# SBUF placement of the split (hi/lo) matmul operands in the key/value, attention and output stages

A Trainium2 kernel in raw Bass, reviewed for correctness before it was run.

## The reference

~~~python
import numpy as np
import jax
import jax.numpy as jnp
def _softmax(x, axis=-1):
    return jax.nn.softmax(x, axis=axis)
def _gelu(x):
    return jax.nn.gelu(x, approximate=True)
def _silu(x):
    return jax.nn.silu(x)
def _sigmoid(x):
    return jax.nn.sigmoid(x)
def _layernorm(x, axis=-1, eps=1e-05):
    m = jnp.mean(x, axis=axis, keepdims=True)
    v = jnp.var(x, axis=axis, keepdims=True)
    return (x - m) / jnp.sqrt(v + eps)
def _scatter_add(tgt, idx, src, axis=0):
    return tgt.at[idx].add(src)
def _segment_sum(src, seg, n):
    return jax.ops.segment_sum(src, seg, n)
kernel_name = 'mk_decoder_postln_d1_seqx_r8_9d1c9c'
def setup_inputs(seed: int=0):
    np.random.seed(seed)
    _w = jnp.asarray
    def _rec_inputs():
        import jax
        import jax.numpy as jnp
        _rk = jax.random.key(seed)
        x = -0.0002928 + 1 * jax.random.normal(jax.random.fold_in(_rk, 1), (4, 256, 512), jnp.float32)
        _lenS = 256 - jax.random.randint(jax.random.fold_in(_rk, 7), (4,), 0, max(1, 256 // 4) + 1, jnp.int32)
        _lenS2 = 1601 - jax.random.randint(jax.random.fold_in(_rk, 8), (4,), 0, max(1, 1601 // 4) + 1, jnp.int32)
        _ctx_4096P = jax.random.normal(jax.random.fold_in(_rk, 11), (4, 16, 512), jnp.float32)
        _ctx_4096c = jax.random.dirichlet(jax.random.fold_in(_rk, 511), 0.3 * jnp.ones((16,), jnp.float32), (4, 1601))
        _ctx_4096t = jnp.einsum('bsk,bkd->bsd', _ctx_4096c, _ctx_4096P)
        _ctx_4096t = _ctx_4096t * jax.lax.rsqrt(jnp.mean(jnp.square(_ctx_4096t)) + 1e-12) * 0.953939
        ctx_4096 = -2.8382e-05 + 0.999851 * (_ctx_4096t + 0.3 * jax.random.normal(jax.random.fold_in(_rk, 611), (4, 1601, 512), jnp.float32))
        _validS = jnp.arange(256)[None, :] < _lenS[:, None]
        _validS2 = jnp.arange(1601)[None, :] < _lenS2[:, None]
        _causal = jnp.tril(jnp.ones((256, 256), dtype=bool))
        mask_1x1xSxS2_ff0 = jnp.where(jnp.ones((1, 1, 256, 1601), dtype=bool), 0.0, -1000000000.0).astype(jnp.float32)
        return (x, ctx_4096, mask_1x1xSxS2_ff0)
    x, ctx_4096, mask_1x1xSxS2_ff0 = _rec_inputs()
    def _L0_attn_setup():
        import jax, jax.numpy as jnp
        import numpy as np
        K_FACTOR = 0.5
        key = jax.random.key(seed)
        k1, k2, k3, k4 = jax.random.split(key, 4)
        B, S, H, I = (1, 256, 512, 1376)
        x = jax.random.normal(k1, (B, S, H), dtype=jnp.float32)
        w_gate = jax.random.normal(k2, (I, H), dtype=jnp.float32) * 0.02
        w_up = jax.random.normal(k3, (I, H), dtype=jnp.float32) * 0.02
        w_down = jax.random.normal(k4, (H, I), dtype=jnp.float32) * 0.02
        return {'x': x, 'w_gate': w_gate, 'w_up': w_up, 'w_down': w_down}
    _L0_attn_all = _L0_attn_setup()
    _L0_attn_in = {k: v for k, v in _L0_attn_all.items() if k in ('w_gate', 'w_up', 'w_down')}
    del _L0_attn_all
    def _L0_xattn_setup():
        import jax, jax.numpy as jnp
        import numpy as np
        B, Q, K, D = (1, 128, 6404, 512)
        H, KVH, HD = (32, 8, 128)
        GROUPS = H // KVH
        EPS = 1e-05
        def _rmsnorm(x, w):
            xf = x.astype(jnp.float32)
            var = jnp.mean(xf * xf, axis=-1, keepdims=True)
            return (xf * jax.lax.rsqrt(var + EPS)).astype(x.dtype) * w
        key = jax.random.key(seed)
        ks = jax.random.split(key, 8)
        s = 0.02
        return {'hidden_states': jax.random.normal(ks[0], (B, Q, D), jnp.float32), 'cross_attention_states': jax.random.normal(ks[1], (B, K, D), jnp.float32), 'attention_mask': jnp.zeros((B, 1, Q, K), jnp.float32), 'Wq': jax.random.normal(ks[2], (H * HD, D), jnp.float32) * s, 'Wk': jax.random.normal(ks[3], (KVH * HD, D), jnp.float32) * s, 'Wv': jax.random.normal(ks[4], (KVH * HD, D), jnp.float32) * s, 'Wo': jax.random.normal(ks[5], (D, H * HD), jnp.float32) * s, 'q_norm_w': jnp.ones((HD,), jnp.float32), 'k_norm_w': jnp.ones((HD,), jnp.float32)}
    _L0_xattn_all = _L0_xattn_setup()
    _L0_xattn_in = {k: v for k, v in _L0_xattn_all.items() if k in ('Wq', 'Wk', 'Wv', 'Wo', 'q_norm_w', 'k_norm_w')}
    del _L0_xattn_all
    def _L0_ffn_setup():
        import jax, jax.numpy as jnp
        import numpy as np
        R = 16
        LORA_ALPHA = 16
        SCALING = LORA_ALPHA / R
        key = jax.random.key(seed)
        kx, kr, ka = jax.random.split(key, 3)
        B, S, D, DO, E = (4, 256, 512, 512, 8)
        x = jax.random.normal(kx, (B, S, D), dtype=jnp.float32)
        bound_r = 1.0 / np.sqrt(D)
        route_w = jax.random.uniform(kr, (E, D), jnp.float32, -bound_r, bound_r)
        bound_a = 1.0 / np.sqrt(D)
        A = jax.random.uniform(ka, (E, R, D), jnp.float32, -bound_a, bound_a)
        kb = jax.random.fold_in(key, 7)
        Bw = jax.random.normal(kb, (E, DO, R), dtype=jnp.float32) * 0.02
        return {'x': x, 'route_w': route_w, 'A': A, 'Bw': Bw}
    _L0_ffn_all = _L0_ffn_setup()
    _L0_ffn_in = {k: v for k, v in _L0_ffn_all.items() if k in ('route_w', 'A', 'Bw')}
    del _L0_ffn_all
    return {'x': x, 'ctx_4096': ctx_4096, 'mask_1x1xSxS2_ff0': mask_1x1xSxS2_ff0, 'L0_attn_w_gate': _L0_attn_in['w_gate'], 'L0_attn_w_up': _L0_attn_in['w_up'], 'L0_attn_w_down': _L0_attn_in['w_down'], 'L0_xattn_Wq': _L0_xattn_in['Wq'], 'L0_xattn_Wk': _L0_xattn_in['Wk'], 'L0_xattn_Wv': _L0_xattn_in['Wv'], 'L0_xattn_Wo': _L0_xattn_in['Wo'], 'L0_xattn_q_norm_w': _L0_xattn_in['q_norm_w'], 'L0_xattn_k_norm_w': _L0_xattn_in['k_norm_w'], 'L0_ffn_route_w': _L0_ffn_in['route_w'], 'L0_ffn_A': _L0_ffn_in['A'], 'L0_ffn_Bw': _L0_ffn_in['Bw']}
def reference(x, ctx_4096, mask_1x1xSxS2_ff0, L0_attn_w_gate, L0_attn_w_up, L0_attn_w_down, L0_xattn_Wq, L0_xattn_Wk, L0_xattn_Wv, L0_xattn_Wo, L0_xattn_q_norm_w, L0_xattn_k_norm_w, L0_ffn_route_w, L0_ffn_A, L0_ffn_Bw):
    import jax
    import jax.numpy as jnp
    def _L0_attn_ref(x, w_gate, w_up, w_down):
        import jax, jax.numpy as jnp
        import numpy as np
        K_FACTOR = 0.5
        s = jax.nn.silu(jnp.einsum('bsh,ih->bsi', x, w_gate))
        B, S, I = s.shape
        k = int(K_FACTOR * I)
        _, idx = jax.lax.top_k(-jnp.abs(s), k)
        flat = s.reshape(B * S, I)
        rows = jnp.arange(B * S)[:, None]
        flat = flat.at[rows, idx.reshape(B * S, k)].set(0.0)
        s = flat.reshape(B, S, I)
        s = s * jnp.einsum('bsh,ih->bsi', x, w_up)
        return jnp.einsum('bsi,hi->bsh', s, w_down)
    def _L0_xattn_ref(hidden_states, cross_attention_states, attention_mask, Wq, Wk, Wv, Wo, q_norm_w, k_norm_w):
        import jax, jax.numpy as jnp
        import numpy as np
        B, Q, K, D = (1, 128, 6404, 512)
        H, KVH, HD = (32, 8, 128)
        GROUPS = H // KVH
        EPS = 1e-05
        def _rmsnorm(x, w):
            xf = x.astype(jnp.float32)
            var = jnp.mean(xf * xf, axis=-1, keepdims=True)
            return (xf * jax.lax.rsqrt(var + EPS)).astype(x.dtype) * w
        bsz, q_len, _ = hidden_states.shape
        kv_len = cross_attention_states.shape[1]
        q = (hidden_states @ Wq.T).reshape(bsz, q_len, H, HD).transpose(0, 2, 1, 3)
        k = (cross_attention_states @ Wk.T).reshape(bsz, kv_len, KVH, HD).transpose(0, 2, 1, 3)
        v = (cross_attention_states @ Wv.T).reshape(bsz, kv_len, KVH, HD).transpose(0, 2, 1, 3)
        q = _rmsnorm(q, q_norm_w)
        k = jnp.repeat(k, GROUPS, axis=1)
        v = jnp.repeat(v, GROUPS, axis=1)
        k = _rmsnorm(k, k_norm_w)
        scale = 1.0 / np.sqrt(HD)
        scores = jnp.einsum('bhqd,bhkd->bhqk', q, k) * scale
        scores = scores + attention_mask[:, :, :, :kv_len]
        probs = jax.nn.softmax(scores.astype(jnp.float32), axis=-1).astype(q.dtype)
        out = jnp.einsum('bhqk,bhkd->bhqd', probs, v)
        out = out.transpose(0, 2, 1, 3).reshape(bsz, q_len, H * HD)
        return out @ Wo.T
    def _L0_ffn_ref(x, route_w, A, Bw):
        import jax, jax.numpy as jnp
        import numpy as np
        R = 16
        LORA_ALPHA = 16
        SCALING = LORA_ALPHA / R
        logits = jnp.einsum('bsd,ed->bse', x, route_w)
        topk_v, topk_idx = jax.lax.top_k(logits, 1)
        E = logits.shape[-1]
        route_weight = jax.nn.one_hot(topk_idx[..., 0], E, dtype=logits.dtype) * topk_v
        h = jnp.einsum('bsd,erd->bser', x, A)
        wh = route_weight[..., None] * h
        out = jnp.einsum('bser,eor->bso', wh, Bw) * SCALING
        return out
    x = _layernorm(x + _L0_attn_ref(x, L0_attn_w_gate, L0_attn_w_up, L0_attn_w_down), axis=-1)
    x = _layernorm(x + _L0_xattn_ref(x, ctx_4096, mask_1x1xSxS2_ff0, L0_xattn_Wq, L0_xattn_Wk, L0_xattn_Wv, L0_xattn_Wo, L0_xattn_q_norm_w, L0_xattn_k_norm_w), axis=-1)
    x = _layernorm(x + _L0_ffn_ref(x, L0_ffn_route_w, L0_ffn_A, L0_ffn_Bw), axis=-1)
    return x
_drawn_inputs = setup_inputs
def setup_inputs(seed=0):
    import zlib
    import numpy as np
    out = dict(_drawn_inputs(seed))
    spreads = {'L0_xattn_q_norm_w': (1.0, 0.6), 'L0_xattn_k_norm_w': (1.0, 0.6)}
    factors = {}
    for name, (base, spread) in spreads.items():
        noise = np.random.default_rng([zlib.crc32(name.encode()), seed]).standard_normal(out[name].shape)
        drawn = base * np.exp(spread * noise) if base else spread * noise
        out[name] = jnp.asarray(drawn.astype(out[name].dtype))
    for name, factor in factors.items():
        out[name] = (out[name] * factor).astype(out[name].dtype)
    return out
~~~

## The kernel before

This version passed the check below.

Parts that the change does not touch are left out, as marked.

~~~python
from contextlib import ExitStack
from dataclasses import dataclass
import concourse.bass as bass
from concourse import mybir
from concourse.alu_op_type import AluOpType as ALU
ACT = mybir.ActivationFunctionType
F32 = mybir.dt.float32
BF16 = mybir.dt.bfloat16
F32R = mybir.dt.float32r
U32 = mybir.dt.uint32
P = 128
B, S, D = 4, 256, 512
KV = 1601
I = 1376
H, G, HD = 32, 8, 128
E, R = 8, 16
T = B * S
TT = T // P
CT = D // P
NK = B * KV
DROP = I // 2
EPS = 1e-5
GW = 512
GB = (I + GW - 1) // GW
IP = (I + P - 1) // P * P
IC = (I + P - 1) // P
IR = I - (IC - 1) * P
KT = (NK + P - 1) // P
LAST_KEY = NK - P
SBUF_START = 16512
AT_IDENT = 0
AT_RAW = 128
AT_ABS = 5760
AT_R0 = 16768
AT_R1 = 28032
AT_C = 39296
AT_X = 43904
AT_S = 46976
AT_P = 49728
AT_SMALL = 52480
AT_END = 53208
def cols(ap, width=P):
    return ap.rearrange("(c p) n -> p c n", p=width)
AHEAD = 32
# ... lines 45 to 67 left out
class Chip:
    def __init__(self, nc, ctx):
        self.nc, self.ctx, self.sems, self.small_at = nc, ctx, {}, AT_SMALL
        self.psum = ctx.enter_context(nc.psum_tensor("banks", [P, 8, 512], F32))
# ... lines 72 to 74 left out
    def sem(self, name):
        if name not in self.sems:
            self.sems[name] = self.ctx.enter_context(self.nc.semaphore(name))
        return self.sems[name]
    def at(self, name, shape, place, dt=F32):
        return self.nc.alloc_sbuf_tensor_at(name, shape, dt, offset=SBUF_START + 4 * place)
    def small(self, name, shape, dt=F32):
        n = 1
        for x in shape[1:]:
            n *= x
        place = self.small_at
        self.small_at += (n + 7) // 8 * 8
        assert self.small_at <= AT_END
        return self.at(name, shape, place, dt)
@dataclass
class Stage:
# ... lines 91 to 100 left out
def gate_and_up(chip, abs_s, xT, WgT, WuT, pS, keys):
    sem, psum, raw = chip.sem, chip.psum, chip.raw
    RAW = 4
    w_raw = raw[:, 0:RAW * I].rearrange("p (r n) -> p r n", r=RAW)
    w_hi = [chip.at(f"w_hi{m}", [P, CT, IP], place, F32R) for m, place in enumerate((AT_R0, AT_R1))]
    w_lo = [chip.at(f"w_lo{m}", [P, CT, IP], place + CT * IP, F32R) for m, place in enumerate((AT_R0, AT_R1))]
    x_raw = chip.at("x_raw", [P, 2, CT, P], AT_X)
    x_hi = chip.at("x_hi", [P, 2, CT, P], AT_X + 2 * D, F32R)
# ... lines 109 to 158 left out
    def scalar(act):
# ... lines 160 to 167 left out
        for n in range(2 * CT):
            act.wait_ge(w_in[n % RAW], 16 * (n // RAW + 1))
            act.copy(w_hi[n // CT][:, n % CT, 0:I], w_raw[:, n % RAW, :]).then_inc(w_hi_done, 1)
            if n == 0:
                split_x(0, 0, 0)
# ... lines 173 to 179 left out
    def vector(dve):
        for n in range(2 * CT):
            dve.wait_ge(w_hi_done, n + 1)
            dve.tensor_tensor(w_lo[n // CT][:, n % CT, 0:I], w_raw[:, n % RAW, :],
                              w_hi[n // CT][:, n % CT, 0:I].bitcast(F32), ALU.subtract).then_inc(w_lo_done, 1)
        def absolute(t, s):
            dve.wait_ge(s_done, done(t))
# ... lines 187 to 191 left out
            dve.tensor_tensor(p_sb[:, s], u_ps, s_sb[:, s], ALU.mult).then_inc(p_done, 1)
        with dve.Fori(0, TT // 2 - 1) as i:
            for s in range(2):
                absolute(2 * i + s, s)
                gate(2 * i + s, s, i)
        absolute(TT - 2, 0)
        gate(TT - 2, 0, TT // 2 - 1)
        absolute(TT - 1, 1)
        keys.early["split_key_weights"](dve)
        gate(TT - 1, 1, TT // 2 - 1)
    def tensor(pe):
        with pe.Fori(0, TT // 2) as i:
            for s in range(2):
                t = 2 * i + s
                pe.wait_ge(x_lo_done, done(t))
                for m, free, ready in ((0, s_done, g_done), (1, p_done, u_done)):
                    pe.wait_ge(free, done(t - 1))
                    for c in range(CT):
                        pe.wait_ge(w_lo_done, CT * m + c + 1)
                        for b in range(GB):
                            w = slice(b * GW, min((b + 1) * GW, I))
                            last = product(pe, (g_ps, u_ps)[m][:, w], x_hi[:, s, c], x_lo[:, s, c],
                                           w_hi[m][:, c, w], w_lo[m][:, c, w], c == 0, c == CT - 1)
                    last.then_inc(ready, 1)
    def open_counts(eng, which):
        if which == "sync":
            begin_dma(eng, *x_in, *p_out)
        if which == "gpsimd":
            begin(eng, x_lo_done)
        if which == "scalar":
            begin(eng, x_hi_done, s_done)
        if which == "vector":
            begin(eng, p_done, abs_done)
        if which == "tensor":
            begin(eng, g_done, u_done)
    return Stage(sync, gpsimd, scalar, vector, tensor, {"open": open_counts})
def key_banks(chip, s):
    return chip.psum[:, 2 * s:2 * s + 2, :].rearrange("p b n -> p (b n)")
def transpose_keys(pe, chip, k_sb, first, s):
    banks = key_banks(chip, s % 3)
    pe.wait_ge(chip.sem("k_sb_done"), done(first + s))
    for g in range(G):
        last = pe.transpose(banks[:, g * P:(g + 1) * P], k_sb[:, g * HD:(g + 1) * HD], chip.ident)
    last.then_inc(chip.sem("kT_done"), 1)
def wait_keys_stored(eng, chip):
    for s in range(2):
        eng.wait_ge(chip.sem(f"v_out{s}"), landed((KT - 1 - s) // 2))
        eng.wait_ge(chip.sem(f"kT_out{s}"), landed((KT - 1 - s) // 2))
def keys_and_values(chip, abs_s, k_sb, WkT, WvT, ctxT, kS, vS, down):
    sem, psum = chip.sem, chip.psum
    N = G * HD
    NB = N // 512
    RING = 3
    STEPS = KT // RING - 1
    assert KT == RING * (STEPS + 1)
    CHUNKS = 2 * NB * CT
    SLOTS = IC - 1
    raw = chip.raw.rearrange("p (r n) -> p r n", r=IC)
    w_raw, first_c = raw[:, 0:SLOTS], raw[:, SLOTS].rearrange("p (c n) -> p c n", c=CT)
    sources = (WkT, WvT)
    w_hi = [chip.at(f"kvw_hi{m}", [P, NB, CT, 512], place, F32R) for m, place in enumerate((AT_R0, AT_R1))]
    w_lo = [chip.at(f"kvw_lo{m}", [P, NB, CT, 512], place + NB * CT * 512, F32R)
            for m, place in enumerate((AT_R0, AT_R1))]
    TAIL = 2 * NB * CT * 512
    flags = chip.at("flags", [P, 2, I], AT_R0 + TAIL, BF16)
    order = chip.at("order", [P, I], AT_R0 + TAIL + I)
    c_raw = chip.at("c_raw", [P, RING, CT, P], AT_C)
    HI_AT, LO_AT = (5, 6, 3), (7, 8, 4)
    c_hi = [chip.at(f"c_hi{s}", [P, CT, P], AT_C + 512 * HI_AT[s], F32R) for s in range(RING)]
    c_lo = [chip.at(f"c_lo{s}", [P, CT, P], AT_C + 512 * LO_AT[s], F32R) for s in range(RING)]
    square = chip.at("square", [P, N], AT_X)
    v_sb = chip.at("v_sb", [P, 2, N], AT_S)
    kT_sb = chip.at("kT_sb", [P, 2, N], AT_P)
    ssq = chip.small("ssq", [P, RING, G])
    var = chip.small("var", [P, RING, G])
    rstd = chip.small("rstd", [P, RING, G])
    bit = chip.small("bit", [P, TT], U32)
    cand = chip.small("cand", [P, TT], U32)
    less = chip.small("less", [P, TT])
    below = chip.small("below", [P, TT], U32)
    thr = chip.small("thr", [P, TT], U32)
    n_less = chip.small("n_less", [P, TT])
    need = chip.small("need", [P, TT])
    equal = flags[:, 0]
    w_in = [sem(f"kvw_in{s}") for s in range(SLOTS)]
    w_hi_done, w_lo_done = sem("kvw_hi_done"), sem("kvw_lo_done")
    c_in = [sem(f"c_in{s}") for s in range(RING)]
    c_hi_done, c_lo_done = sem("c_hi_done"), sem("c_lo_done")
    k_done, v_done, kT_done = sem("k_done"), sem("v_done"), sem("kT_done")
    ssq_done, var_done, rstd_done = sem("ssq_done"), sem("var_done"), sem("rstd_done")
    k_sb_done, v_sb_done, kT_sb_done = sem("k_sb_done"), sem("v_sb_done"), sem("kT_sb_done")
    v_half, v_half_sb = sem("v_half"), sem("v_half_sb")
    v_out = [sem(f"v_out{s}") for s in range(2)]
    kT_out = [sem(f"kT_out{s}") for s in range(2)]
    chain = sem("bit_chain")
    pool_passed, dve_passed, sp_passed = sem("pool_passed_k"), sem("dve_passed_k"), sem("sp_passed_k")
    def k_banks(s):
        return key_banks(chip, s)
    v_bank = NB * RING
    v_ps = psum[:, v_bank:v_bank + NB, :].rearrange("p b n -> p (b n)")
    BODY = 2 * RING
    TRIPS = STEPS // 2
    LAST = KT - 1
    def tiles(eng, step, trips=TRIPS, stop=KT):
        with eng.Fori(0, trips) as i:
            for s in range(BODY):
                step(i, s)
        for t in range(BODY * trips, stop):
            step(t // BODY, t % BODY)
    def fresh(i, s):
        t = BODY * i + s
        return (LAST_KEY, KT * P - NK) if isinstance(i, int) and t == LAST else (t * P, 0)
    def is_tile(i, s):
        return not isinstance(i, int) or BODY * i + s < KT
    def c_source(i, s):
        return first_c if isinstance(i, int) and BODY * i + s == 0 else c_raw[:, s % RING]
    def load_w(sp, n):
        j = n % (CHUNKS // 2) // CT
        sp.dma_start(w_raw[:, n % SLOTS], cols(sources[n // (CHUNKS // 2)])[:, n % CT, j * 512:(j + 1) * 512]
                     ).then_inc(w_in[n % SLOTS], 16)
    def load_c(sp, i, s):
        sp.wait_ge(c_lo_done, done(BODY * i + s - RING))
        sp.dma_start(c_raw[:, s % RING], cols(ctxT)[:, :, bass.ds(fresh(i, s)[0], P)]).then_inc(c_in[s % RING], 16)
    def first_loads(sp):
        sp.dma_start(first_c, cols(ctxT)[:, :, 0:P]).then_inc(c_in[0], 16)
        for n in range(SLOTS):
            load_w(sp, n)
    def loads(sp):
        for t in range(1, RING):
            load_c(sp, 0, t)
# ... lines 322 to 344 left out
    def gpsimd(pool):
        def split_c(i, s):
            pool.wait_ge(c_hi_done, done(BODY * i + s))
            pool.tensor_tensor(c_lo[s % RING][:], c_source(i, s), c_hi[s % RING][:].bitcast(F32),
                               ALU.subtract).then_inc(c_lo_done, 1)
        def step(i, s):
# ... lines 351 to 362 left out
    def scalar(act):
        def split_c(i, s):
            act.wait_ge(c_in[s % RING], landed(2 * i + s // RING))
            act.wait_ge(v_done, done(BODY * i + s - RING))
            act.copy(c_hi[s % RING][:], c_source(i, s)).then_inc(c_hi_done, 1)
        split_c(0, 0)
        for n in range(CHUNKS):
# ... lines 370 to 376 left out
            m, j = n // (CHUNKS // 2), n % (CHUNKS // 2) // CT
            act.copy(w_hi[m][:, j, n % CT], w_raw[:, n % SLOTS]).then_inc(w_hi_done, 1)
        def squares(i, s):
            t = BODY * i + s
# ... lines 381 to 414 left out
    def split_weights(dve, chunks):
        for n in chunks:
            m, j = n // (CHUNKS // 2), n % (CHUNKS // 2) // CT
            dve.wait_ge(w_hi_done, n + 1)
            dve.tensor_tensor(w_lo[m][:, j, n % CT], w_raw[:, n % SLOTS], w_hi[m][:, j, n % CT].bitcast(F32),
                              ALU.subtract).then_inc(w_lo_done, 1)
    def vector(dve):
# ... lines 422 to 493 left out
    def tensor(pe):
        def project(i, s, which, out, blocks=range(NB), first=False):
            for j in blocks:
                for c in range(CT):
                    if first:
                        pe.wait_ge(w_lo_done, CT * (NB * which + j) + c + 1)
                    last = product(pe, out[:, j * 512:(j + 1) * 512], c_hi[s % RING][:, c], c_lo[s % RING][:, c],
                                   w_hi[which][:, j, c], w_lo[which][:, j, c], c == 0, c == CT - 1)
            return last
        def keys(i, s, first=False):
            pe.wait_ge(c_lo_done, done(BODY * i + s))
            pe.wait_ge(kT_sb_done, done(BODY * i + s - RING))
            project(i, s, 0, k_banks(s % RING), range(NB), first).then_inc(k_done, 1)
        def values(i, s, first=False):
            pe.wait_ge(v_sb_done, done(BODY * i + s - 1))
            project(i, s, 1, v_ps, range(NB), first).then_inc(v_done, 1)
        def step(i, s):
            keys(i, s + 1)
# ... lines 512 to 525 left out
        down.early["transpose_gates"](pe, 0, 0)
        project(i, s, 1, v_ps, range(1, NB)).then_inc(v_done, 1)
    def open_counts(eng, which):
        if which == "sync":
# ... lines 530 to 541 left out
def down_and_norm(chip, keep, x1T_hi, x1T_lo, x, WdT, pS, x1S, k_sb, queries):
    sem, psum, ident = chip.sem, chip.psum, chip.ident
    w_raw = chip.raw.rearrange("p (c n) -> p c n", c=IC)
    w_hi = chip.at("wd_hi", [P, IC, D], AT_R0, F32R)
    w_lo = chip.at("wd_lo", [P, IC, D], AT_R0 + IC * D, F32R)
    GN = IC * P
    hT_hi = [chip.at(f"hT_hi{s}", [P, GN], AT_C + GN * s, F32R) for s in range(2)]
    hT_lo = [chip.at(f"hT_lo{s}", [P, GN], AT_C + GN * (2 + s), F32R) for s in range(2)]
    p_sb = chip.at("pd_sb", [P, 2, GN], AT_R1 + 2 * CT * T)
    x_sb = chip.at("xd_sb", [P, 2, D], AT_X + 2 * 1024)
    y_sb = chip.at("yd_sb", [P, 2, D], AT_SMALL - 2 * D)
# ... lines 553 to 573 left out
    FIRST, LAST = 1, TT - 4
# ... lines 575 to 620 left out
    def gpsimd(pool):
# ... lines 622 to 627 left out
        for n in range(1, IC, 2):
            pool.wait_ge(w_hi_done, n + 1)
            pool.tensor_tensor(w_lo[0:rows(n), n], w_raw[0:rows(n), n], w_hi[0:rows(n), n].bitcast(F32), ALU.subtract
                               ).then_inc(w_odd, 1)
        def step(i, m):
# ... lines 633 to 636 left out
    def split_w(act, tiles):
        for n in tiles:
            if n == 0:
                act.wait_ge(w_in, 32)
            act.copy(w_hi[0:rows(n), n], w_raw[0:rows(n), n]).then_inc(w_hi_done, 1)
    def split_gates_hi(act, i, m):
        act.wait_ge(hT_done, done(2 * i + m))
# ... lines 644 to 669 left out
    def split_w_rest(dve, n):
        dve.wait_ge(w_hi_done, n + 1)
        dve.tensor_tensor(w_lo[0:rows(n), n], w_raw[0:rows(n), n], w_hi[0:rows(n), n].bitcast(F32), ALU.subtract
                          ).then_inc(w_even, 1)
    def vector(dve):
# ... lines 675 to 697 left out
        split_w_rest(dve, 2)
        dve.memset(w_hi[IR:P, IC - 1, :].bitcast(F32), 0.0).then_inc(w_pads, 1)
        dve.memset(w_lo[IR:P, IC - 1, :].bitcast(F32), 0.0).then_inc(w_pads, 1)
        split_w_rest(dve, 4)
# ... lines 702 to 735 left out
    def tensor(pe):
        def down(i, m, tiles):
            for c in tiles:
# ... lines 739 to 745 left out
                k = slice(c * P, (c + 1) * P)
                last = product(pe, y_ps(m % 2), hT_hi[m % 2][:, k], hT_lo[m % 2][:, k], w_hi[:, c], w_lo[:, c],
                               c == 0, c == IC - 1)
                if c == IC - 1:
# ... lines 750 to 794 left out
def queries(chip, x1T_hi, x1T_lo, WqT, qn, kn, qS, attention):
    sem, psum, ident = chip.sem, chip.psum, chip.ident
    HG = H // G
    W = HG * HD
    BODY = 2 * TT
    TRIPS = G // 2
    LAG = 3
    w_raw = chip.raw[:, 0:2 * CT * W].rearrange("p (r c n) -> p r c n", r=2, c=CT)
    SLOT = ((AT_S, AT_S + CT * W), (AT_R0, AT_R0 + CT * W))
    w_hi = [chip.at(f"wq_hi{r}", [P, CT, W], SLOT[r][0], F32R) for r in range(2)]
    w_lo = [chip.at(f"wq_lo{r}", [P, CT, W], SLOT[r][1], F32R) for r in range(2)]
    square = chip.at("square_q", [P, 2, W], AT_R0 + 2 * CT * W)
    q_sb = chip.at("q_sb", [P, 4, W], AT_R0 + 2 * CT * W + 2 * W)
    qT_sb = chip.at("qT_sb", [P, 4, W], AT_R0 + 2 * CT * W + 6 * W)
    wn = chip.small("wn", [P, 2])
    w_qk = chip.small("w_qk", [P, 1])
# ... lines 811 to 876 left out
    def split_hi(act, i, r, c):
        act.wait_ge(w_in[r], landed(i))
        act.wait_ge(q_done, done(BODY * i + TT * (r + 1) - 1 - BODY))
        act.copy(w_hi[r][:, c], w_raw[:, r, c]).then_inc(w_hi_done, 1)
    def squares(act, i, s):
        n = BODY * i + s
# ... lines 883 to 903 left out
    def split_lo(dve, i, r, c):
        dve.wait_ge(w_hi_done, done(CT * (2 * i + r) + c))
        dve.tensor_tensor(w_lo[r][:, c], w_raw[:, r, c], w_hi[r][:, c].bitcast(F32), ALU.subtract
                          ).then_inc(w_lo_done, 1)
    def split_first_lo(dve):
# ... lines 909 to 937 left out
    def project(pe, i, s):
# ... lines 939 to 941 left out
        for c in range(CT):
            if t == 0:
                pe.wait_ge(w_lo_done, done(CT * (2 * i + r) + c))
            at = slice(t * P, (t + 1) * P)
            last = product(pe, psum[:, bank(i, s)], x1T_hi[:, c, at], x1T_lo[:, c, at], w_hi[r][:, c], w_lo[r][:, c],
                           c == 0, c == CT - 1)
        last.then_inc(q_done, 1)
    def tensor(pe):
        def step(i, s):
            ahead = upcoming(i, s)
            if ahead is not None:
                project(pe, i, ahead)
            pe.wait_ge(q_sb_done, done(BODY * i + s))
            for h in range(HG):
                last = pe.transpose(psum[:, bank(i, s), h * P:(h + 1) * P], q_sb[:, s % 4, h * HD:(h + 1) * HD], ident)
            last.then_inc(qT_done, 1)
            if last_trip(i):
                attention.early["tensor"](pe, s - TT)
        project(pe, 0, 2)
        pe.wait_ge(sem("x1T_lo_done"), done(TT - 1))
        steps(pe, step)
    def open_counts(eng, which):
        if which == "sync":
            begin_dma(eng, *w_in, *qT_out)
        if which == "gpsimd":
            begin(eng, var_done, rstd_done)
        if which == "scalar":
            begin(eng, w_hi_done, ssq_done)
        if which == "vector":
            begin(eng, w_lo_done, q_sb_done, qT_sb_done)
        if which == "tensor":
            begin(eng, q_done, qT_done)
    return Stage(sync, gpsimd, scalar, vector, tensor, {
        "open": open_counts, "first_loads": first_loads, "norm_weights": norm_weights, "project": project,
        "split_first_hi": split_first_hi, "split_first_lo": split_first_lo, "squares": squares})
def attention(chip, mask, qS, kS, vS, oS, output):
    sem, psum, ident, raw = chip.sem, chip.psum, chip.ident, chip.raw
    ITEMS = B * G
    UNITS = 2 * ITEMS
    QT = 4
    QW = QT * P
    SB, SW = 4, 402
    KP = SB * SW
    PP = (KV + P - 1) // P * P
    NT = (KV + P - 1) // P
    KR = KV - (NT - 1) * P
    LAG = 3
    TB = 3
    RING = 4
    BODY = 4
    TRIPS = UNITS // BODY
    AT = {0: 1, 2: 2, 5: 3, 10: 0}
    INVERT_AT = {0: 0, 3: 1, 5: 2, 8: 3}
    BY_VECTOR = sorted((at + 1 + LAG) % NT for at in AT)
    BY_SCALAR = [kt for kt in range(NT) if kt not in BY_VECTOR]
    assert NT * BODY % RING == 0 and KP >= KV + KV % 2
    ends = [0, KP, KP + NT * HD, KP + NT * HD + 2 * QW]
    k_raw, v_raw, q_raw = (raw[:, a:b] for a, b in zip(ends, ends[1:]))
    minus_mask = chip.at("minus_mask", [P, S // P, KP], AT_ABS)
    p_sb = [chip.at("p_even", [P, QT, PP], 9088), chip.at("p_odd", [P, QT, PP], AT_R1)]
    def pair(name, shape, *places):
        return [chip.at(f"{name}{s}", [P, *shape], place, F32R) for s, place in enumerate(places)]
    k_hi = pair("k_hi", (SB, 512), AT_C, AT_R0)
    k_lo = pair("k_lo", (SB, 512), AT_C + SB * 512, AT_R0 + SB * 512)
    q_hi = pair("q_hi", (2 * QW,), AT_C + 2 * SB * 512, AT_R0 + 2 * SB * 512)
    q_lo = pair("q_lo", (2 * QW,), AT_C + 2 * SB * 512 + 2 * QW, 48768)
    v_hi = pair("v_hi", (NT * HD,), 45440, 49792)
    v_lo = pair("v_lo", (NT * HD,), 47104, AT_R1 + QT * PP)
    pT_hi = chip.at("pT_hi", [P, RING, QW], 36352, F32R)
    pT_lo = chip.at("pT_lo", [P, RING, QW], AT_R1 - RING * QW, F32R)
    o_sb = chip.at("o_sb", [P, 2, QW], 51456)
    t_min = chip.small("t_min", [P, 2 * QT])
    p_sum = chip.small("p_sum", [P, 2 * QT])
    p_inv = chip.small("p_inv", [P, 2 * QT])
    def t_bank(m):
        return psum[:, SB + m % (NT * BODY) % TB, :]
    mask_in, k_in, q_in, v_in = (sem(name) for name in ("mask_in", "k_in", "q_in", "v_in"))
    pads, mask_done = sem("pads_a"), sem("mask_done")
    kq_hi, kq_lo = sem("kq_hi"), sem("kq_lo")
    v_hi_done, v_lo_done = sem("v_hi_done"), sem("v_lo_done")
    s_done = sem("s_done_a")
    t_done, e_done, inv_done, p_done = sem("t_done"), sem("e_done"), sem("inv_done"), sem("p_done_a")
    pT_done, pT_lo_done = sem("pT_done"), sem("pT_lo_done")
    pT_hi_act, pT_hi_dve = sem("pT_hi_act"), sem("pT_hi_dve")
    pv_done = sem("pv_done")
    o_done = sem("o_done")
    o_out = [sem(f"o_out{s}") for s in range(2)]
    pool_passed, dve_passed = sem("pool_passed_a"), sem("dve_passed_a")
    o_ps = psum[:, SB + TB, :]
    def banked(ap):
        return ap.rearrange("p (b n) -> p b n", b=SB)
    def rows(kt):
        return P if kt < NT - 1 else KR
    def schedule(eng, position):
        with eng.Fori(0, TRIPS - 1) as i:
            for u in range(BODY):
                for kt in range(NT):
                    position(i, u, kt)
        for u in range(BODY):
            for kt in range(NT):
                position(TRIPS - 1, u, kt)
    def last_trip(i):
        return isinstance(i, int) and i == TRIPS - 1
    def exists(i, u):
        return u < BODY or not last_trip(i)
    def scored(u, kt):
        return (u + 1, AT[kt]) if AT[kt] else (u + 2, 0)
    def transposed(u, kt):
        return (u, kt + LAG) if kt + LAG < NT else (u + 1, kt + LAG - NT)
    def tile(i, u, j):
        return QT * (BODY * i + u) + j
    def key_step(i, u, kt):
        return NT * (BODY * i + u) + kt
    def share_step(i, u, kt, share):
        return len(share) * (BODY * i + u) + share.index(kt)
    def split(raw, hi, lo, at):
        return raw[at], [x[at] for x in hi], [x[at] for x in lo]
    def keys(blocks):
        return split(banked(k_raw), [x[:, :, 0:SW] for x in k_hi], [x[:, :, 0:SW] for x in k_lo], (slice(0, P), blocks))
    def columns(a, b):
        return slice(0, P), slice(a, b)
    KQ = [keys(slice(0, SB // 2)), keys(slice(SB // 2, SB)), split(q_raw, q_hi, q_lo, columns(0, 2 * QW))]
    V = [split(v_raw, v_hi, v_lo, columns(0, NT * HD // 2)), split(v_raw, v_hi, v_lo, columns(NT * HD // 2, NT * HD))]
    SPLIT_AT = {1: 0, 4: 1, 9: 2}
# ... lines 1066 to 1220 left out
    def subtract_mask(dve, i, u, j, spare=0):
        n = QT * (u % 2) + j
        wait_apart(dve, s_done, done(tile(i, u, j)), dve_passed)
        dve.tensor_tensor_reduce(banked(p_sb[u % 2][:, j, 0:KP]), psum[:, 0:SB, 0:SW],
                                 banked(minus_mask[:, j % 2]), 1.0, 3.4028235e38, ALU.add, ALU.min, t_min[:, n:n + 1]
                                 ).then_inc(t_done, 1)
# ... lines 1227 to 1273 left out
    def score(pe, i, u, j):
# ... lines 1275 to 1277 left out
        pe.wait_ge(t_done, done(tile(i, u, j) - 1))
        for b in range(SB):
            last = product(pe, psum[:, b, 0:SW], q_hi[slot][:, q], q_lo[slot][:, q],
                           k_hi[slot][:, b, 0:SW], k_lo[slot][:, b, 0:SW], True, True)
        last.then_inc(s_done, 1)
    def early_tensor(pe, s):
# ... lines 1284 to 1286 left out
            score(pe, 0, 0, s - 1)
        if s == 6:
            score(pe, 0, 1, 0)
    def tensor(pe):
        def transpose_p(i, u, kt):
            m, n = NT * u + kt, key_step(i, u, kt)
            if kt == 0:
                pe.wait_ge(p_done, done(tile(i, u, QT - 1)))
            pe.wait_ge(pT_lo_done, done(n - 1 if m % (NT * BODY) == 0 else n - TB))
            for j in range(QT):
                last = pe.transpose(t_bank(m)[0:rows(kt), P * j:P * (j + 1)],
                                    p_sb[u % 2][:, j, P * kt:P * kt + rows(kt)], ident)
            last.then_inc(pT_done, 1)
        def weigh_values(i, u, kt):
            m, n, slot = NT * u + kt, key_step(i, u, kt), u // 2 % 2
            r, d = rows(kt), slice(HD * kt, HD * (kt + 1))
            if kt == 0:
                pe.wait_ge(v_lo_done, done(len(V) * (2 * i + u // 2 + 1) - 1))
                pe.wait_ge(o_done, done(BODY * i + u - 1))
            pe.wait_ge(pT_lo_done, done(n))
            product(pe, o_ps, v_hi[slot][0:r, d], v_lo[slot][0:r, d], pT_hi[0:r, m % RING], pT_lo[0:r, m % RING],
                    kt == 0, kt == NT - 1).then_inc(pv_done, 1)
        def position(i, u, kt):
            if kt in AT and exists(i, scored(u, kt)[0]):
                score(pe, i, *scored(u, kt))
            weigh_values(i, u, kt)
            if exists(i, transposed(u, kt)[0]):
                transpose_p(i, *transposed(u, kt))
        pe.wait_ge(sem("qT_sb_done"), done(TT * G - 1))
        for kt in range(LAG):
            transpose_p(0, 0, kt)
        schedule(pe, position)
    def open_counts(eng, which):
        if which == "sync":
            begin_dma(eng, k_in, q_in, v_in, *o_out)
        if which == "gpsimd":
            begin(eng, v_lo_done, p_done)
        if which == "scalar":
            begin(eng, kq_hi, v_hi_done, e_done, pT_hi_act, o_done)
        if which == "vector":
            begin(eng, kq_lo, t_done, inv_done, pT_hi_dve, pT_lo_done)
        if which == "tensor":
            begin(eng, s_done, pT_done, pv_done)
    return Stage(sync, gpsimd, scalar, vector, tensor, {
        "open": open_counts, "first_loads": first_loads, "last_v": last_v, "gpsimd": early_gpsimd,
        "scalar": early_scalar, "vector": early_vector, "tensor": early_tensor})
def wait_attention_stored(eng, chip):
    for s in range(2):
        eng.wait_ge(chip.sem(f"o_out{s}"), landed(B * H // 2 - 1))
def output_and_experts(chip, oS, x1S, WoT, AT, routeT, BwT, out):
    sem, psum, ident, raw = chip.sem, chip.psum, chip.ident, chip.raw
    QUADS = H // 4
    JOINT = 2 * QUADS
    STEPS = TT * QUADS
    WR, OR = 3, 4
    W = 4 * P
    RING = 3
    LEAD = RING - 1
    w_raw = raw[:, 0:WR * 2 * D].rearrange("p (r h n) -> p r h n", r=WR, h=2)
    o_raw = raw[:, WR * 2 * D:WR * 2 * D + OR * W].rearrange("p (r n) -> p r n", r=OR)
    QUAD_AT = (AT_C, AT_C + 8 * D, AT_ABS, AT_ABS + 8 * D, AT_ABS + 16 * D, 25088, 25088 + 8 * D, 25088 + 16 * D)
    w_hi = [chip.at(f"wo_hi{c}", [P, 4, D], QUAD_AT[c], F32R) for c in range(QUADS)]
    w_lo = [chip.at(f"wo_lo{c}", [P, 4, D], QUAD_AT[c] + 4 * D, F32R) for c in range(QUADS)]
    o_hi = chip.at("o_hi", [P, RING, W], 22016, F32R)
    o_lo = chip.at("o_lo", [P, RING, W], 22016 + RING * W, F32R)
    y1_sb = chip.at("y1_sb", [P, 2, D], 18048)
    y2_sb = chip.at("y2_sb", [P, 2, D], 18048 + 2 * D)
    x2_sb = chip.at("x2_sb", [P, 2, D], 18048 + 4 * D)
    wh_sb = chip.at("wh_sb", [P, 2, E * R], 18048 + 6 * D)
    whT_sb = chip.at("whT_sb", [P, 2, P], 18048 + 6 * D + 2 * P)
    expert_in = chip.at("expert_in", [P, CT, E * R + E], 37376)
    expert_out = chip.at("expert_out", [P, D], 38016)
    x1_sb = chip.at("x1_in", [P, 2, D], 47488)
    x2T_sb = chip.at("x2T_sb", [P, 2, D], 47488 + 2 * D)
    out_sb = chip.at("out_sb", [P, 2, D], 47488 + 4 * D)
    stats = chip.small("stats", [P, 2, TT, 6])
    mv = chip.small("mv", [P, 2, TT, 2])
    rstd = chip.small("rstd_f", [P, 2, TT])
    rank = chip.small("rank", [P, E])
    best = chip.small("best", [P, TT])
    ranked = chip.small("ranked", [P, TT, E])
    first = chip.small("first", [P, TT])
    route = chip.small("route", [P, TT, E])
    w_in = [sem(f"wo_in{s}") for s in range(WR)]
    o_in = [sem(f"o_in{s}") for s in range(OR)]
    x1_in, expert_loaded, consts = [sem(f"x1_in{s}") for s in range(2)], sem("expert_loaded"), sem("consts")
    w_hi_done, w_lo_done = sem("wo_hi_done"), sem("wo_lo_done")
    o_hi_done, o_lo_done = sem("o_hi_done"), sem("o_lo_done")
    step_done = sem("step_done")
    chain = sem("chain_f")
    mv_done = [sem(f"mv_done_f{k}") for k in range(2)]
    rstd_done = [sem(f"rstd_done_f{k}") for k in range(2)]
    x2_done = sem("x2_done")
    x2T_done, x2T_sb_done, h_done, wh_done = sem("x2T_done"), sem("x2T_sb_done"), sem("h_done_f"), sem("wh_done")
    whT_done, whT_sb_done, f_done = sem("whT_done"), sem("whT_sb_done"), sem("f_done")
    out_done, out_out = sem("out_done"), [sem(f"out_out{s}") for s in range(2)]
    SUM, NORM, TURN, LOGITS, TURN_BACK, EXPERT, END = range(7)
    def summed(t):
        return JOINT if t < 2 else JOINT + (t - 1) * QUADS
    def phase(n, t):
        return n - summed(t) - (2 if t == 1 else 0)
    def y_bank(t):
        return psum[:, t % 3, :]
    x2T_ps, h_ps, whT_ps, f_ps = (psum[:, 3 + k, :] for k in range(4))
    SLOTS = range(STEPS + END + 1)
    def tile(n):
        return (n % 2, n // 2) if n < JOINT else (n // QUADS, n % QUADS)
    def load_w(sp, n):
        sp.dma_start(w_raw[:, n % WR], cols(WoT)[:, 2 * n:2 * n + 2, :]).then_inc(w_in[n % WR], 16)
    def load_o(sp, n):
        t, c = tile(n)
        sp.dma_start(o_raw[:, n % OR], oS[t // 2 * QUADS + c, t % 2]).then_inc(o_in[n % OR], 16)
    def load_x1(sp, t):
        sp.dma_start(x1_sb[:, t % 2], x1S[t * P:(t + 1) * P, :]).then_inc(x1_in[t % 2], 16)
    def first_loads(sp):
        for n in range(WR):
            load_w(sp, n)
            load_o(sp, n)
        load_o(sp, WR)
    def sync(sp):
        for s in range(2):
            sp.wait_ge(sem(f"x1_out{s}"), landed(TT // 2 - 1))
        for n in SLOTS:
            if n == 2:
                sp.dma_start(expert_in[:, :, 0:E * R], cols(AT)).then_inc(expert_loaded, 16)
# ... lines 1412 to 1444 left out
    def split_hi(act, n):
        if n < JOINT:
            act.wait_ge(w_in[n % WR], 16 * (n // WR + 1))
            act.copy(w_hi[n // 2][:, n % 2 * 2:n % 2 * 2 + 2], w_raw[:, n % WR]).then_inc(w_hi_done, 1)
        act.wait_ge(o_in[n % OR], 16 * (n // OR + 1))
        if n >= RING:
            act.wait_ge(step_done, n - RING + 1)
        act.copy(o_hi[:, n % RING], o_raw[:, n % OR]).then_inc(o_hi_done, 1)
    def early_scalar(act, u, kt):
        if u == -1 and kt in (3, 7):
# ... lines 1455 to 1466 left out
    def split_lo(dve, n):
        if n < JOINT:
            at = slice(n % 2 * 2, n % 2 * 2 + 2)
            dve.wait_ge(w_hi_done, n + 1)
            dve.tensor_tensor(w_lo[n // 2][:, at], w_raw[:, n % WR], w_hi[n // 2][:, at].bitcast(F32), ALU.subtract
                              ).then_inc(w_lo_done, 1)
        dve.wait_ge(o_hi_done, n + 1)
        dve.tensor_tensor(o_lo[:, n % RING], o_raw[:, n % OR], o_hi[:, n % RING].bitcast(F32), ALU.subtract
                          ).then_inc(o_lo_done, 1)
    def early_vector(dve, u, kt):
# ... lines 1477 to 1529 left out
    def tensor(pe):
        def multiply(n):
# ... lines 1532 to 1536 left out
            for h in range(4):
                if n < JOINT and t == 0 and h % 2 == 0:
                    pe.wait_ge(w_lo_done, 2 * c + h // 2 + 1)
                q = slice(h * P, (h + 1) * P)
                last = product(pe, y_bank(t), o_hi[:, r, q], o_lo[:, r, q], w_hi[c][:, h], w_lo[c][:, h],
                               c == 0 and h == 0, c == QUADS - 1 and h == 3)
            last.then_inc(step_done, 1)
# ... lines 1544 to 1576 left out
def decoder_layer(nc, x, xT, ctxT, mask, WgT, WuT, WdT, WqT, WkT, WvT, WoT, qn, kn, routeT, AT, BwT, out):
    pS = nc.dram_tensor("gated_products", (TT, P, I), F32).ap()
    kS = nc.dram_tensor("keys", (G, HD, NK), F32).ap()
    vS = nc.dram_tensor("values", (NK, G * HD), F32).ap()
    x1S = nc.dram_tensor("x1", (T, D), F32).ap()
    qS = nc.dram_tensor("queries", (B, G, HD, H // G, S), F32).ap()
    oS = nc.dram_tensor("attended", (B * H // 4, S // P, HD, 4 * P), F32).ap()
    with ExitStack() as whole:
        chip = Chip(nc, whole)
        abs_s = chip.at("abs_s", [P, TT, I], AT_ABS)
        k_sb = chip.at("k_sb", [P, G * HD], AT_X + 2 * D)
        x1T_hi = chip.at("x1T_hi", [P, CT, T], AT_R1, F32R)
        x1T_lo = chip.at("x1T_lo", [P, CT, T], AT_R1 + CT * T, F32R)
        output = output_and_experts(chip, oS, x1S, WoT, AT, routeT, BwT, out)
        attend = attention(chip, mask, qS.rearrange("b g d h q -> (b g) d (h q)"), kS, vS, oS, output)
# ... lines 1592 to 1648 left out
def kernel(x, ctx_4096, mask_1x1xSxS2_ff0, L0_attn_w_gate, L0_attn_w_up, L0_attn_w_down, L0_xattn_Wq, L0_xattn_Wk,
# ... lines 1650 to 1675 left out
    args = {name: nc.dram_tensor(name + "_in", a.shape, mybir.dt.from_np(a.dtype), kind="ExternalInput").ap()
            for name, a in arrays.items()}
    out = nc.dram_tensor("out", (T, D), F32, kind="ExternalOutput").ap()
# ... lines 1679 to 1682 left out
~~~

## The change

The change moves the F32R high and low halves that feed the matmuls to new SBUF word offsets, and leaves the arithmetic and the semaphores alone. In the key/value stage the value weights shift by 64 words, each ring slot keeps its context high and low halves side by side, and the third slot moves behind the value weights in the R1 region. In attention the second key slot starts 40 words lower. In the output stage the eight Wo quads and the `o_hi`/`o_lo` ring shift into slack left by neighbouring buffers.

~~~diff
--- before.py
+++ after.py
@@ -248,18 +248,19 @@
     SLOTS = IC - 1
     raw = chip.raw.rearrange("p (r n) -> p r n", r=IC)
     w_raw, first_c = raw[:, 0:SLOTS], raw[:, SLOTS].rearrange("p (c n) -> p c n", c=CT)
     sources = (WkT, WvT)
-    w_hi = [chip.at(f"kvw_hi{m}", [P, NB, CT, 512], place, F32R) for m, place in enumerate((AT_R0, AT_R1))]
+    W_AT = (AT_R0, AT_R1 + 64)
+    w_hi = [chip.at(f"kvw_hi{m}", [P, NB, CT, 512], place, F32R) for m, place in enumerate(W_AT)]
     w_lo = [chip.at(f"kvw_lo{m}", [P, NB, CT, 512], place + NB * CT * 512, F32R)
-            for m, place in enumerate((AT_R0, AT_R1))]
+            for m, place in enumerate(W_AT)]
     TAIL = 2 * NB * CT * 512
     flags = chip.at("flags", [P, 2, I], AT_R0 + TAIL, BF16)
     order = chip.at("order", [P, I], AT_R0 + TAIL + I)
     c_raw = chip.at("c_raw", [P, RING, CT, P], AT_C)
-    HI_AT, LO_AT = (5, 6, 3), (7, 8, 4)
-    c_hi = [chip.at(f"c_hi{s}", [P, CT, P], AT_C + 512 * HI_AT[s], F32R) for s in range(RING)]
-    c_lo = [chip.at(f"c_lo{s}", [P, CT, P], AT_C + 512 * LO_AT[s], F32R) for s in range(RING)]
+    SLOT_AT = (AT_C + 3 * 512 + 8, AT_C + 5 * 512 + 24, AT_R1 + TAIL + P)
+    c_hi = [chip.at(f"c_hi{s}", [P, CT, P], SLOT_AT[s], F32R) for s in range(RING)]
+    c_lo = [chip.at(f"c_lo{s}", [P, CT, P], SLOT_AT[s] + 512, F32R) for s in range(RING)]
     square = chip.at("square", [P, N], AT_X)
     v_sb = chip.at("v_sb", [P, 2, N], AT_S)
     kT_sb = chip.at("kT_sb", [P, 2, N], AT_P)
     ssq = chip.small("ssq", [P, RING, G])
@@ -1000,10 +1001,10 @@
     minus_mask = chip.at("minus_mask", [P, S // P, KP], AT_ABS)
     p_sb = [chip.at("p_even", [P, QT, PP], 9088), chip.at("p_odd", [P, QT, PP], AT_R1)]
     def pair(name, shape, *places):
         return [chip.at(f"{name}{s}", [P, *shape], place, F32R) for s, place in enumerate(places)]
-    k_hi = pair("k_hi", (SB, 512), AT_C, AT_R0)
-    k_lo = pair("k_lo", (SB, 512), AT_C + SB * 512, AT_R0 + SB * 512)
+    k_hi = pair("k_hi", (SB, 512), AT_C, AT_R0 - 40)
+    k_lo = pair("k_lo", (SB, 512), AT_C + SB * 512, AT_R0 - 40 + SB * 512)
     q_hi = pair("q_hi", (2 * QW,), AT_C + 2 * SB * 512, AT_R0 + 2 * SB * 512)
     q_lo = pair("q_lo", (2 * QW,), AT_C + 2 * SB * 512 + 2 * QW, 48768)
     v_hi = pair("v_hi", (NT * HD,), 45440, 49792)
     v_lo = pair("v_lo", (NT * HD,), 47104, AT_R1 + QT * PP)
@@ -1343,13 +1344,14 @@
     RING = 3
     LEAD = RING - 1
     w_raw = raw[:, 0:WR * 2 * D].rearrange("p (r h n) -> p r h n", r=WR, h=2)
     o_raw = raw[:, WR * 2 * D:WR * 2 * D + OR * W].rearrange("p (r n) -> p r n", r=OR)
-    QUAD_AT = (AT_C, AT_C + 8 * D, AT_ABS, AT_ABS + 8 * D, AT_ABS + 16 * D, 25088, 25088 + 8 * D, 25088 + 16 * D)
+    QUAD_AT = (AT_C - 88, AT_C + 8 * D - 24, AT_ABS - 64, AT_ABS + 8 * D - 48, AT_ABS + 16 * D - 8,
+               25088 - 80, 25088 + 8 * D - 56, 25088 + 16 * D - 40)
     w_hi = [chip.at(f"wo_hi{c}", [P, 4, D], QUAD_AT[c], F32R) for c in range(QUADS)]
     w_lo = [chip.at(f"wo_lo{c}", [P, 4, D], QUAD_AT[c] + 4 * D, F32R) for c in range(QUADS)]
-    o_hi = chip.at("o_hi", [P, RING, W], 22016, F32R)
-    o_lo = chip.at("o_lo", [P, RING, W], 22016 + RING * W, F32R)
+    o_hi = chip.at("o_hi", [P, RING, W], 21888, F32R)
+    o_lo = chip.at("o_lo", [P, RING, W], 21888 + RING * W, F32R)
     y1_sb = chip.at("y1_sb", [P, 2, D], 18048)
     y2_sb = chip.at("y2_sb", [P, 2, D], 18048 + 2 * D)
     x2_sb = chip.at("x2_sb", [P, 2, D], 18048 + 4 * D)
     wh_sb = chip.at("wh_sb", [P, 2, E * R], 18048 + 6 * D)
~~~

## The check

The check is the build for the chip, then a run in the instruction-level simulator with its race detector on. The run must end, and the outputs must be finite and agree with the reference within bounds. The ways it can end:

A. it passes
B. a data race: two accesses to the same memory (SBUF, PSUM or DRAM) that nothing orders, a PSUM bank conflict among them
C. a semaphore race: a wait that different increments can meet, or an increment or clear that is not ordered with a wait and can change what the wait sees
D. deadlock or hang: instructions wait on each other for ever, whether the build finds the cycle, the simulator stops, or the run times out
E. NaN or inf turns up in an output or on the way
F. wrong values: finite, but they differ from the reference by more than the check allows
G. a read of memory that was never written or still holds another tile's data, or an access out of bounds
H. the build refuses the kernel: no space, an operand or instruction that the hardware rules do not allow, or a check of the builder such as low-precision accumulation
I. the chip stops the program with an error

## The review, before the run

Only addresses change, so semaphore counts, shapes, dtypes and arithmetic are as before. The question is which buffers alive at the same time now share words. Offsets below are in 4-byte words.

**Output stage.**
- Each quad is 4096 words: 39208–43304, 43368–47464, 5696–9792, 9808–13904, 13944–18040, 25008–29104, 29128–33224 and 33240–37336.
- Neighbours are `y1_sb` at 18048, `expert_in` at 37376 and `x1_in` at 47488. None is touched.
- `o_hi`/`o_lo` cover 21888–24960. They start exactly where attention's `q_hi1` ends (20864+1024) and stop below quad 5 and `pT_lo` (25984).
- Quad 0 reaches down to 39208, above the end of `pT_hi` (38400).
- Quad 1 takes the last 24 words of `k_lo0`. Those are columns 488–511 of a block of which only `0:SW` (402) is used.
- Quad 2 takes the last 64 words of raw. The output stage uses 5120 of raw's 5632 words and attention uses 4296.
- All of this looks safe.

**Attention.** `k_hi1`/`k_lo1` cover 16728–20824. `p_even` ends at 15744 and `q_hi1` begins at 20864. Safe.

**Key/value stage, AT_C.** `c_raw` covers 0–1536, slot 0 covers 1544–2568 and slot 1 covers 2584–3608, so they are disjoint. The down stage's `hT_lo0` (2816–4224) overlaps slot 1, as it overlapped slots 0 and 1 before. The last tile does not use slot 1.

**Key/value stage, R1: the place that deserves the least trust.**
- `TAIL` = 2·2·4·512 = 8192. With `AT_R1 + 64`, `w_lo[1]` ends at R1+8256.
- Slot 2 sits at `AT_R1 + TAIL + P`. `c_hi[2]` is R1+8320–8832 and `c_lo[2]` is R1+8832–9344.
- The down stage, unchanged, has `p_sb = chip.at("pd_sb", [P, 2, GN], AT_R1 + 2 * CT * T)`. With 2·4·1024 = 8192 and GN = 1408, its slot 0 is R1+8192–9600 and its slot 1 is R1+9600–11008.
- Slot 0 therefore contains all of `c_hi[2]` and `c_lo[2]`, plus the last 64 columns of the final `w_lo[1]` chunk. In the old layout the value weights ended exactly at R1+8192 and nothing in this stage lay above.

Stage order does not keep these apart, because the down stage starts early. At the end of the key/value `tensor` program stand `down.early["transpose_gates"](pe, 0, 0)` and then `project(i, s, 1, v_ps, range(1, NB)).then_inc(v_done, 1)`.

KT = 51 = 3·17, and 8 trips of 6 tiles leave tiles 48, 49 and 50. The last tile has s = 2, which is ring slot 2. So gate tile 0 must be loaded into `pd_sb` and masked before the last value projection. That projection still reads `c_hi[2]`, `c_lo[2]` and `w_lo[1][:, 1, 3]`.

The prefetch of `pS` cannot wait for the last `v_done`, since that would deadlock with the transpose. Its waits were written for a region that nothing in this stage used. Nothing shown orders the DMA write, or the masking write, after the earlier PE reads of slot 2 or against ScalarE's `act.copy(c_hi[s % RING][:], ...)`.
- If the load comes early, the ring's writes trample the gates.
- If it comes late, it tramples the context halves.

Either way a race detector that works on addresses sees conflicting unordered accesses. If a hidden wait happened to order every pair, the values would be wrong instead.

A second doubt is the first write of slot 2 (tile 2). It now lies in the up-projection's `w_lo1` (R1+5632–11264). `split_c` itself waits only on `c_in` and `v_done`, so safety depends on ScalarE having already waited for the last `u_done`.

The hidden lines leave one escape: gate tile 0 might use `pd_sb` slot 1. `hT_hi[m % 2]` and `y_ps(m % 2)` make slot 0 far more likely.

Build: all ranges stay inside SBUF and every offset is a multiple of 8 words, so no refusal is expected. No wait or increment changes, so neither a hang nor a semaphore race is expected.

Chances: A 0.09, B 0.80, C 0.01, D 0.01, E 0.01, F 0.06, G 0.01, H 0.01, I 0.00.

Forecast: B

## The result

The version failed with a data race.

~~~text
RaceCondition: Single-core race (core 0)
WRITE(pd_sb_131) without proper synchronization with prior op READ(kvw_lo1_141) which is PE instruction #623, but this WRITE is only synchronized with PE instructions through #576. The current op is SDMA packets on HWDGE queue of SP (qSPDynamicHW) engines 0,1,2,3,4,5,6,7,8,9,10,11,12,13,14,15 (#47 on engine 0).
Prior Instruction I-6148 :  PE Matmult out=[dt.float32@banks_set+3584:[[4096, 128], [1, 512]]] in=[dt.float32r@kvw_lo1_141_set+3584:[[4096, 128], [1, 512]], dt.float32r@c_hi0_145_set+384:[[512, 128], [1, 128]]] start_tensor_calc=False stop_tensor_calc=False tile_size=(128, 128) tile_position=(0, 0) 
Current Instruction I-301 :  SP DMACopy out=[dt.float32@pd_sb_131_set:[[2816, 128], [1, 1376]]] in=[dt.float32@gated_products_set:[[1376, 128], [1, 1376]]] queue=qSPDynamicHW mode=Copy oob_is_err=True cce_op=AluOpType.bypass single_packet=False ant_dge_precooked=True  update:S[pd_in0]+=16
~~~

## The repair

A later version passed the same check. Against the failing version:

~~~diff
--- before.py
+++ after.py
@@ -250,20 +250,20 @@
     w_raw, first_c = raw[:, 0:SLOTS], raw[:, SLOTS].rearrange("p (c n) -> p c n", c=CT)
     sources = (WkT, WvT)
     W_AT = (AT_R0, AT_R1 + 64)
     w_hi = [chip.at(f"kvw_hi{m}", [P, NB, CT, 512], place, F32R) for m, place in enumerate(W_AT)]
     w_lo = [chip.at(f"kvw_lo{m}", [P, NB, CT, 512], place + NB * CT * 512, F32R)
             for m, place in enumerate(W_AT)]
     TAIL = 2 * NB * CT * 512
     flags = chip.at("flags", [P, 2, I], AT_R0 + TAIL, BF16)
     order = chip.at("order", [P, I], AT_R0 + TAIL + I)
-    c_raw = chip.at("c_raw", [P, RING, CT, P], AT_C)
-    SLOT_AT = (AT_C + 3 * 512 + 8, AT_C + 5 * 512 + 24, AT_R1 + TAIL + P)
+    c_raw = chip.at("c_raw", [P, RING, CT, P], AT_C - 32)
+    SLOT_AT = (AT_C + 5 * 512 - 8, AT_C + 7 * 512, AT_C + 3 * 512 - 24)
     c_hi = [chip.at(f"c_hi{s}", [P, CT, P], SLOT_AT[s], F32R) for s in range(RING)]
     c_lo = [chip.at(f"c_lo{s}", [P, CT, P], SLOT_AT[s] + 512, F32R) for s in range(RING)]
     square = chip.at("square", [P, N], AT_X)
     v_sb = chip.at("v_sb", [P, 2, N], AT_S)
     kT_sb = chip.at("kT_sb", [P, 2, N], AT_P)
     ssq = chip.small("ssq", [P, RING, G])
     var = chip.small("var", [P, RING, G])
     rstd = chip.small("rstd", [P, RING, G])
     bit = chip.small("bit", [P, TT], U32)
@@ -542,19 +542,19 @@
         "split_key_weights": lambda dve: split_weights(dve, range(CHUNKS // 2))})
 def down_and_norm(chip, keep, x1T_hi, x1T_lo, x, WdT, pS, x1S, k_sb, queries):
     sem, psum, ident = chip.sem, chip.psum, chip.ident
     w_raw = chip.raw.rearrange("p (c n) -> p c n", c=IC)
     w_hi = chip.at("wd_hi", [P, IC, D], AT_R0, F32R)
     w_lo = chip.at("wd_lo", [P, IC, D], AT_R0 + IC * D, F32R)
     GN = IC * P
     hT_hi = [chip.at(f"hT_hi{s}", [P, GN], AT_C + GN * s, F32R) for s in range(2)]
     hT_lo = [chip.at(f"hT_lo{s}", [P, GN], AT_C + GN * (2 + s), F32R) for s in range(2)]
-    p_sb = chip.at("pd_sb", [P, 2, GN], AT_R1 + 2 * CT * T)
+    p_sb = chip.at("pd_sb", [P, 2, GN], AT_R1 + 2 * CT * T + P)
     x_sb = chip.at("xd_sb", [P, 2, D], AT_X + 2 * 1024)
     y_sb = chip.at("yd_sb", [P, 2, D], AT_SMALL - 2 * D)
     x1_sb = chip.at("x1_sb", [P, 2, D], AT_X + 1024)
     stats = chip.small("stats_d", [P, 2, 6])
     mv = chip.small("mv_d", [P, 2, 2])
     rstd = chip.small("rstd_d", [P, 2])
     w_in = sem("wd_in")
     p_in = [sem(f"pd_in{s}") for s in range(2)]
     x_in = [sem(f"xd_in{s}") for s in range(2)]
@@ -1340,19 +1340,19 @@
     JOINT = 2 * QUADS
     STEPS = TT * QUADS
     WR, OR = 3, 4
     W = 4 * P
     RING = 3
     LEAD = RING - 1
     w_raw = raw[:, 0:WR * 2 * D].rearrange("p (r h n) -> p r h n", r=WR, h=2)
     o_raw = raw[:, WR * 2 * D:WR * 2 * D + OR * W].rearrange("p (r n) -> p r n", r=OR)
     QUAD_AT = (AT_C - 88, AT_C + 8 * D - 24, AT_ABS - 64, AT_ABS + 8 * D - 48, AT_ABS + 16 * D - 8,
-               25088 - 80, 25088 + 8 * D - 56, 25088 + 16 * D - 40)
+               24832 + 256 - 80, 25088 + 8 * D - 56, 25088 + 16 * D - 40)
     w_hi = [chip.at(f"wo_hi{c}", [P, 4, D], QUAD_AT[c], F32R) for c in range(QUADS)]
     w_lo = [chip.at(f"wo_lo{c}", [P, 4, D], QUAD_AT[c] + 4 * D, F32R) for c in range(QUADS)]
     o_hi = chip.at("o_hi", [P, RING, W], 21888, F32R)
     o_lo = chip.at("o_lo", [P, RING, W], 21888 + RING * W, F32R)
     y1_sb = chip.at("y1_sb", [P, 2, D], 18048)
     y2_sb = chip.at("y2_sb", [P, 2, D], 18048 + 2 * D)
     x2_sb = chip.at("x2_sb", [P, 2, D], 18048 + 4 * D)
     wh_sb = chip.at("wh_sb", [P, 2, E * R], 18048 + 6 * D)
     whT_sb = chip.at("whT_sb", [P, 2, P], 18048 + 6 * D + 2 * P)
~~~

## Which parts matter

Each of these was run through the same check:

- only the part of the repair at lines 259 to 260 (from `c_raw = chip.at("c_raw", [P, RING, CT, P], AT_C)`) of the failing version: failed with a data race, as before
- only the part of the repair at lines 551 to 551 (from `p_sb = chip.at("pd_sb", [P, 2, GN], AT_R1 + 2 * CT * T)`) of the failing version: failed with a data race ("RaceCondition: Single-core race (core 0) / WRITE(c_hi2_147) without proper synchronization with prior op WRITE(pd_sb_131) that updates pd_in0 to 528, but this WRITE only waited on pd_in0 >= 0. The prior op is SDMA packets on HWDGE queue of SP (qSPDynamicHW) engines 0,1,2,3,4,5,6,7,8,9,10,11,12,13,14,15 (#47 on engine 0). / Prior Instruction I-301 :  SP DMACopy out=[dt.float32@pd_sb_131_set:[[2816, 128], [1, 1376]]] in=[dt.float32@gated_products_set:[[1376, 128], [1, 1376]]] queue=qSPDynamicHW mode=Copy oob_is_err=True cce_op=AluOpType.bypass single_packe")
- only the part of the repair at lines 1349 to 1349 (from `25088 - 80, 25088 + 8 * D - 56, 25088 + 16 * D - 40)`) of the failing version: failed with a data race, as before
- the repair without its part at lines 259 to 260 (from `c_raw = chip.at("c_raw", [P, RING, CT, P], AT_C)`) of the failing version: failed with a data race ("RaceCondition: Single-core race (core 0) / WRITE(c_hi2_147) without proper synchronization with prior op WRITE(pd_sb_131) that updates pd_in0 to 528, but this WRITE only waited on pd_in0 >= 0. The prior op is SDMA packets on HWDGE queue of SP (qSPDynamicHW) engines 0,1,2,3,4,5,6,7,8,9,10,11,12,13,14,15 (#47 on engine 0). / Prior Instruction I-301 :  SP DMACopy out=[dt.float32@pd_sb_131_set:[[2816, 128], [1, 1376]]] in=[dt.float32@gated_products_set:[[1376, 128], [1, 1376]]] queue=qSPDynamicHW mode=Copy oob_is_err=True cce_op=AluOpType.bypass single_packe")
- the repair without its part at lines 551 to 551 (from `p_sb = chip.at("pd_sb", [P, 2, GN], AT_R1 + 2 * CT * T)`) of the failing version: failed with a data race, as before
- the repair without its part at lines 1349 to 1349 (from `25088 - 80, 25088 + 8 * D - 56, 25088 + 16 * D - 40)`) of the failing version: passed the check

## Why

**The fault.** Two offsets in the change send key/value operands into words that another stage already owns. `W_AT = (AT_R0, AT_R1 + 64)` moves the value weights up by 64 words. The third entry of `SLOT_AT`, `AT_R1 + TAIL + P`, puts ring slot 2 above them. The down stage, untouched, keeps `p_sb = chip.at("pd_sb", [P, 2, GN], AT_R1 + 2 * CT * T)`.

In words relative to `AT_R1`:

- `pd_sb` starts at 2·4·1024 = 8192. Slot 0 is 8192–9600, and the reported DMA writes 1376 words of it, 8192–9568.
- `w_lo[1]` is 64+4096 to 64+8192, that is 4160–8256. Its last 64 words lie in `pd_sb` slot 0.
- `c_hi[2]` is 8320–8832 and `c_lo[2]` is 8832–9344. Both lie wholly in `pd_sb` slot 0.

Before the change the value weights ended at 8192 and the ring lay at `AT_C`, so the early load of gates needed no order against these operands.

**The message.**

- The prior read is `kvw_lo1_141_set+3584`, 512 wide. With 4096 elements per partition that is block j=1, c=3, at 7744–8256.
- The output `banks_set+3584` is bank 7, which is `v_bank` + 1, so it is a value projection. The other operand, `c_hi0`, says a tile of ring slot 0.
- The writer loads gate tile 0, since the source has offset zero in `gated_products`, into `pd_sb` at offset zero, slot 0.
- That DMA is synchronized with PE only through #576, and the read is #623. The shared words are 8192–8256.

**The repair.** Two parts are needed together.

- The first sets `SLOT_AT = (AT_C + 5 * 512 - 8, AT_C + 7 * 512, AT_C + 3 * 512 - 24)` and puts `c_raw` at `AT_C - 32`. Relative to `AT_C`, `c_raw` is -32–1504, slot 2 is 1512–2536, slot 0 is 2552–3576 and slot 1 is 3584–4608. They are disjoint and end at `AT_X`. Ring slot 2 has left R1. The 32 words below `AT_C` are pad columns (1376 to 1408) of the last chunk of the up-projection's `w_lo1`, which the split shown does not write.
- The second moves `pd_sb` up by `P` to 8320–11136, past the end of `w_lo[1]` at 8256. It ends at word 39168, below `c_raw` at 39264.

The runs decide this. With the ring part alone the race is as before, because the 64-word tail still overlaps. With the `pd_sb` part alone the race becomes WRITE(c_hi2) against WRITE(pd_sb), because the tail is then clear but slot 2 still lies wholly in `pd_sb`, starting exactly at its new start. The third part, `24832 + 256 - 80`, equals `25088 - 80` and does nothing: the repair passes without it.

This is a cure, not a silencing. The accesses no longer share an address and no wait was altered. The other moves, in attention and in the output stage, remain in the passing version, as does `AT_R1 + 64`.

**Not settled.** The prefetch's waits and the loop that issues it are in lines left out. The runs do not show whether slot 2 in R1 also raced with the up-projection's `w_lo1`. Restoring only the key/value placement of the version before should also remove the overlap (not run).

## On a chip

Yes, it would do harm: the operands are at fixed SBUF offsets, so a gate load that lands early replaces value weights' low halves and context halves with gate data, and a late `c_hi[2]` write spoils the gates. The final value projection is placed after `down.early["transpose_gates"](pe, 0, 0)`, so the tail of `w_lo[1]` would probably be overwritten before that read on every run. This rests on the code, with the helper's body left out, and on the Trainium skill's page "Trainium Architecture — The Big Picture", which calls unsynchronised concurrent access to the same memory a real hazard; no chip run is shown.

## The review in hindsight

The review was right, and the step that decided it was carrying the new R1 ranges across to a stage the diff does not touch: `pd_sb` slot 0 at R1+8192–9600 against `w_lo[1]` ending at R1+8256 and ring slot 2 at R1+8320–9344. It then showed that stage order gives no protection, because the gate transpose precedes the last value projection in the same PE program. Both overlaps it named appeared in the runs, one in the failing version and one when only `pd_sb` was moved.

Its argument centred on the last tile, which reads `c_hi[2]`. The read the tool named uses `c_hi0`, so it belongs to a slot 0 tile and not to that last projection. The review's wider sentence about unordered PE reads spoke of slot 2 and did not extend the argument to the weight tail, which every value projection reads whatever its ring slot. That would have made the 64-word overlap the more exposed of the two.

The escape it left open, gate tile 0 in `pd_sb` slot 1, is closed by the message, which writes slot 0.

## What to carry to other kernels

When a change moves fixed-offset buffers, list the word ranges of every buffer in that region, including those of neighbouring stages the diff does not touch. A later stage that prefetches early is alive at the same time as the stage before it, so look for its loads before trusting stage order. After fixing one overlap, recompute all the ranges: here moving `pd_sb` alone or the ring alone still left a race.
